# A change to a kernel

A Trainium2 kernel in raw Bass. Each change is traced through the code before it is run; then its result is given, and at the end why.

## The kernel

This version passes the check below. Parts that the changes do not touch are left out, as marked.

~~~python
from contextlib import ExitStack
import numpy as np
import concourse.bass as bass
from concourse import mybir
F32 = mybir.dt.float32
ALU = mybir.AluOpType
ACT = mybir.ActivationFunctionType
AX = mybir.AxisListType
P = 128
S = 64
C = 32
G = P // C
PX = S * S
M1 = M2 = 12
KX = 2 * M1
MODES = M1 * M2
HALF = MODES // 2
CH = 512
NCH = PX // CH
NB = 18
# ... lines 21 to 24 left out
def shape_constants():
# ... lines 26 to 29 left out
    kx = np.concatenate([np.arange(M1), np.arange(S - M1, S)]).astype(f)
# ... lines 31 to 43 left out
    for g in range(G):
        for s in range(2):
            for a2 in range(2):
                for r in range(4):
                    for b in range(4):
                        p, x = 32 * g + 16 * a2 + 4 * r + b, 16 * r + 4 * (2 * s + a2) + b
                        c, sn = np.cos(ang * x * kx), np.sin(ang * x * kx)
                        for k in range(2):
                            cols, part = slice(16 * k, 16 * k + M1), slice(M1 * k, M1 * k + M1)
                            im = slice(32 + 16 * k, 32 + 16 * k + M1)
                            dftx[p, s, 0, cols], dftx[p, s, 1, cols] = c[part], sn[part]
                            dftx[p, s, 0, im], dftx[p, s, 1, im] = -sn[part], c[part]
    idftx = np.zeros((2, 2, 32, 2, 2, P))
    for h in range(2):
        for r in range(4):
            for a in range(4):
                for b in range(4):
                    p, x = 32 * b + 16 * h + 4 * r + a, 16 * r + 4 * a + b
                    c, sn = np.cos(ang * x * kx) / S, np.sin(ang * x * kx) / S
                    for j in range(2):
                        idftx[j, 0, 0:KX, 0, h, p], idftx[j, 0, 0:KX, 1, h, p] = c, sn
                        idftx[j, 1, 0:KX, 0, h, p], idftx[j, 1, 0:KX, 1, h, p] = -sn, c
# ... lines 66 to 69 left out
    ft = np.stack([ft.real, ft.imag], 0).reshape(2, 3, 2, M1, 2, 6).transpose(2, 0, 1, 4, 3, 5)
# ... lines 71 to 86 left out
def at_least(eng, sem, value):
    if isinstance(value, int) and value <= 0:
        return
    eng.wait_ge(sem, value)
def walk(eng, n, body, head=2):
# ... lines 92 to 101 left out
        body(n - 2, 0, n // 2 - 1, False)
        body(n - 1, 1, n // 2 - 1, True)
def walk4(eng, n, body):
    for i in range(4):
        body(i, i, 0, False)
    if n > 8:
        with eng.Fori(1, n // 4 - 1) as m:
            for j in range(4):
                body(4 * m + j, j, m, False)
    for j in range(4):
        body(n - 4 + j, j, n // 4 - 1, j == 3)
class Semaphores:
    def __init__(self, ctx, nc):
        def sem(name):
            return ctx.enter_context(nc.semaphore(name))
        self.in_a = sem("in_a")
        self.in_b = sem("in_b")
        self.par_in = sem("par_in")
        self.const_in = sem("const_in")
        self.u_in0 = sem("u_in0")
        self.u_in1 = sem("u_in1")
        self.u_in2 = sem("u_in2")
        self.u_in3 = sem("u_in3")
        self.y_in0 = sem("y_in0")
        self.y_in1 = sem("y_in1")
        self.bn_done = sem("bn_done")
        self.tr_done = sem("tr_done")
        self.vt_ready = sem("vt_ready")
        self.fy_done = sem("fy_done")
        self.a_ready = sem("a_ready")
        self.t2_done = sem("t2_done")
        self.a2_ready = sem("a2_ready")
        self.fx_done = sem("fx_done")
        self.sp_ready = sem("sp_ready")
        self.sp_out0 = sem("sp_out0")
        self.sp_out1 = sem("sp_out1")
        self.w_in = sem("w_in")
        self.w_tmp = sem("w_tmp")
        self.w_fix = sem("w_fix")
        self.mix_done = sem("mix_done")
        self.mix_low = sem("mix_low")
        self.mix_high = sem("mix_high")
        self.y_out0 = sem("y_out0")
        self.y_out1 = sem("y_out1")
        self.ix_done = sem("ix_done")
        self.s_ready = sem("s_ready")
        self.tt_done = sem("tt_done")
        self.t_ready = sem("t_ready")
        self.um_done = sem("um_done")
        self.uo_ready = sem("uo_ready")
        self.st_done = sem("st_done")
        self.u_out0 = sem("u_out0")
        self.u_out1 = sem("u_out1")
        self.u_out2 = sem("u_out2")
        self.u_out3 = sem("u_out3")
        self.step = sem("step")
        self.aggr = sem("aggr")
        self.pe_step = sem("pe_step")
        self.act_step = sem("act_step")
        self.hq_done = sem("hq_done")
        self.hq_ready = sem("hq_ready")
# ... lines 163 to 168 stand in the diff
        self.ev_v = sem("ev_v")
        self.sq_done = sem("sq_done")
        self.zt_done = sem("zt_done")
        self.zed_done = sem("zed_done")
        self.zq_done = sem("zq_done")
        self.yt_ready = sem("yt_ready")
        self.pw_done = sem("pw_done")
        self.pw_ready = sem("pw_ready")
        self.range = range(self.in_a.num, self.pw_ready.num + 1)
def end_phase(nc, sems):
    nc.gpsimd.sem_clear(sems.range)
    nc.all_engine_barrier()
class Chain:
    def __init__(self, eng, sem, base=0):
        self.eng, self.sem, self.base, self.n = eng, sem, base, 0
    def then(self, ins):
        self.n += 1
        ins.then_inc(self.sem, 1)
        self.eng.wait_ge(self.sem, self.base + self.n)
def transform_y(nc, K, ps, vt):
    for t in range(2):
        for a in range(4):
            for g in range(G):
                rows = slice(C * a, C * a + C)
                rhs = vt[rows, g, :].rearrange("p (x t c) -> p t x c", t=2, c=C)[:, t]
                ins = nc.tensor.matmul(ps[C * g:C * g + C, a, :], K["dfty"][rows, t, :], rhs, start=(t == 0), stop=(t == 1))
    return ins
def transform_x(nc, K, ps, at):
    for s in range(2):
        for t in range(2):
            for j in range(2):
                for g in range(G):
                    rows = slice(C * g, C * g + C)
                    ins = nc.tensor.matmul(ps[64 * j:64 * j + 64, g, 0:6 * C], K["dftx"][rows, s, t, :],
                                           at[rows, s, :, 16 * t + 6 * j:16 * t + 6 * j + 6],
                                           start=(s == 0 and t == 0), stop=(s == 1 and t == 1))
    return ins
def turn_pixels(nc, vt, px, half, g):
    at = 1024 * g + CH * half
    return nc.vector.transpose(vt[:, g, CH * half:CH * half + CH], px[:, at:at + CH])
def turn_rows(nc, at, ps, s):
    return nc.vector.transpose(at[:, s], ps[:, 2 * s:2 * s + 2].rearrange("p a (x c) -> p c a x", c=C))
def turn_modes(nc, sp, ps, g):
    return nc.vector.transpose(sp[:, g].rearrange("p x k -> p k x"), ps[:, g, 0:6 * C].rearrange("p (c k) -> p k c", k=6))
PIECES = 8
def turn_weights(eng, w_in, done, K, k):
    w, tmp, base = K["mixw"], K["mixtmp"], 3 * PIECES * k
    eng.wait_ge(w_in, 64)
    rows = slice(64 * k + C, 64 * k + 2 * C)
    size = C * MODES // PIECES
    for t in range(PIECES):
        re, im = (w[rows, size * t:size * t + size, j] for j in range(2))
        at_least(eng, done, base + 3 * t)
        eng.tensor_copy(tmp[rows, :], re).then_inc(done, 1)
        eng.wait_ge(done, base + 3 * t + 1)
        eng.tensor_scalar(re, im, -1.0, None, ALU.mult).then_inc(done, 1)
        eng.wait_ge(done, base + 3 * t + 2)
        eng.tensor_copy(im, tmp[rows, :]).then_inc(done, 1)
    eng.wait_ge(done, base + 3 * PIECES)
def load_weights(eng, s, K, fw, layer, block):
    k = block // 2
    src = fw[k][layer].rearrange("i o x y r -> i (o x y) r")
    eng.dma_start(K["mixw"][C * block:C * block + C], src).then_inc(s.w_in, 16)
def image_phase(nc, sems, K, images, isp, fw, grid_mid):
    s = sems
    with ExitStack() as ctx:
# ... lines 235 to 240 left out
        junk = ctx.enter_context(nc.sbuf_tensor("im_junk", [P, 2, PX], F32))
        ps = ctx.enter_context(nc.psum_tensor("im_ps", [P, 2, 4, CH], F32))
        gram = K["gram"]
        block = ctx.enter_context(nc.Block())
        @block.sync
        def _(eng):
            img = images.rearrange("(g c) (r a b) y -> a c g r (b y)", g=G, r=4, a=4)
            for a in range(4):
                for g in range(G):
                    eng.dma_start(px[C * a:C * a + C, 1024 * g:1024 * g + 1024].rearrange("p (r m) -> p r m", r=4), img[a][:, g])\
                        .then_inc(s.u_in0, 16)
            for block in range(4):
                load_weights(eng, s, K, fw, 0, block)
            eng.dma_start(flat[:, :], images.rearrange("b x y -> b (x y)")).then_inc(s.in_a, 16)
            eng.dma_start(mid[:, :, :], grid_mid.rearrange("(o q) m -> o q m", o=1).broadcast_to([P, 2, PX])).then_inc(s.in_b, 16)
            eng.wait_ge(s.sp_ready, G)
            for j in range(2):
                for k in range(2):
                    for ri in range(2):
                        rows = slice(64 * j + C * ri, 64 * j + C * ri + C)
                        eng.dma_start(isp[k, ri, j].rearrange("(g c) m -> c g m", g=G),
                                      sp[rows, :, 16 * k:16 * k + M1].rearrange("p g x k -> p g (x k)")).then_inc(s.sp_out0, 16)
            eng.wait_ge(s.sp_out0, 128)
        @block.scalar
        def _(act):
            act.wait_ge(s.in_a, 16)
            nc.scalar.activation(junk[:, 1, :], flat[:, :], ACT.Square, accum_out=gram[:, 0:1]).then_inc(s.act_step, 1)
            act.wait_ge(s.act_step, 1)
            nc.scalar.activation(junk[:, 1, :], flat[:, :], ACT.Identity, accum_out=gram[:, 3:4]).then_inc(s.act_step, 1)
        @block.vector
        def _(dve):
            dve.wait_ge(s.u_in0, 16 * 16)
            for half in range(2):
                for g in range(G):
                    turn_pixels(nc, vt, px, half, g).then_inc(s.vt_ready, 1)
            dve.wait_ge(s.fy_done, 1)
            for q in range(2):
                turn_rows(nc, at, ps[:, 0], q).then_inc(s.a2_ready, 1)
            dve.wait_ge(s.fx_done, 1)
            for g in range(G):
                turn_modes(nc, sp, ps[:, 1], g).then_inc(s.sp_ready, 1)
            dve.wait_ge(s.in_a, 16)
            dve.wait_ge(s.in_b, 16)
            for q in range(2):
                at_least(dve, s.step, q)
                nc.vector.tensor_tensor_reduce(junk[:, 0, :], flat[:, :], mid[:, q, :], 1.0, 0.0, ALU.mult, ALU.add,
                                               gram[:, 1 + q:2 + q]).then_inc(s.step, 1)
            for k in range(2):
                turn_weights(dve, s.w_in, s.w_fix, K, k)
        @block.tensor
        def _(pe):
            pe.wait_ge(s.vt_ready, 2 * G)
            pe.nop(nofuse=True)
            transform_y(nc, K, ps[:, 0], vt).then_inc(s.fy_done, 1)
            pe.wait_ge(s.a2_ready, 2)
            pe.nop(nofuse=True)
            transform_x(nc, K, ps[:, 1], at).then_inc(s.fx_done, 1)
def mix_phase(nc, sems, tag, K, B, xsp, ysp, par, layer, first, last, grid_ft):
    s = sems
    NP = 8
    PB = B // NP
    with ExitStack() as ctx:
# ... lines 303 to 308 stand in the diff
        zb = ctx.enter_context(nc.psum_tensor(f"m_pz{tag}", [P, 2, 2, CH], F32))
        wv = K["mixw"][:, :, :].rearrange("p (o x y) r -> p x y r o", o=C, x=M1)
        wflat = K["mixw"][:, :, :].rearrange("p m r -> p (m r)")
        folds = 2 * C * MODES // CH
# ... lines 313 to 320 stand in the diff
                eng.wait_ge(s.s_ready, 3)
                for q in range(2):
                    for k in range(2):
                        for ri in range(2):
                            at = 64 * k + C * ri + 1
                            for j in range(2):
                                eng.dma_start(raw[at:at + 3, q, j], grid_ft[k, ri, :, j].rearrange("p (o m) -> p o m", o=1)
                                              .broadcast_to([3, PB, HALF])).then_inc(s.const_in, 16)
            for p in range(NP):
                if p >= 2:
                    eng.wait_ge(s.xm_v, p - 1)
                    eng.wait_ge(s.xm_a, p - 1)
                if first:
                    for k in range(2):
                        for ri in range(2):
                            at = 64 * k + C * ri
# ... lines 337 to 373 stand in the diff
                    act.wait_ge(s.st_done, 1)
                nc.scalar.activation(junk[:, 0, lo:CH], yb[:, nb, 0, lo:CH], ACT.Square,
                                     accum_out=acc[:, Y2 + 2 * n:Y2 + 2 * n + 1]).then_inc(s.sq_done, 1)
                if n == 0:
                    nc.scalar.activation(junk[64:P, 0, 0:P], yb[64:P, 0, 0, 0:P], ACT.Square,
# ... lines 379 to 388 stand in the diff
            ve.memset(acc[:, :], 0.0).then_inc(s.s_ready, 1)
            if first:
                for q in range(2):
                    ve.memset(raw[:, q], 0.0).then_inc(s.s_ready, 1)
                for n in range(folds):
                    dve.wait_ge(s.pw_done, n + 1)
                    ve.tensor_copy(wflat[:, CH * n:CH * n + CH], zb[:, 0, n % 2, :]).then_inc(s.pw_ready, 1)
                dve.wait_ge(s.pw_done, folds + 1)
                ve.tensor_copy(K["pwbd"][:, :], zb[:, 1, 0, 0:P]).then_inc(s.pw_ready, 1)
                dve.wait_ge(s.pw_done, folds + 2)
                ve.tensor_copy(K["pst"][:, :], zb[:, 1, 1, 0:4]).then_inc(s.pw_ready, 1)
                dve.wait_ge(s.const_in, 128 * 2)
            for p in range(NP):
# ... lines 402 to 423 stand in the diff
                if n == 1:
                    dve.wait_ge(s.step, 1)
                product(n, 0, slice(P if n == 0 else 0, CH), slice(0, P), YZ + 2 * n).then_inc(s.zt_done, 1)
                if n == 0:
                    product(n, 0, slice(0, P), slice(64, P), YZ + 2 * NB).then_inc(s.step, 1)
                    ve.tensor_copy(zc[:, :], zb[0:C, 0, 0, 0:P]).then_inc(s.step, 1)
                    dve.wait_ge(s.step, 2)
# ... lines 431 to 444 stand in the diff
                            dve.wait_ge(s.step, x)
                        ve.tensor_tensor_reduce(junk[0:64, 3, at:at + B], yo[0:64, 0, :, x], yo[0:64, 0, :, KX - x], 1.0, 0.0,
                                                ALU.mult, ALU.add, acc[0:64, PAIR + x - 1:PAIR + x]).then_inc(s.step, 1)
        @block.tensor
        def _(pe):
            if first:
                for n in range(folds):
                    at_least(pe, s.pw_ready, n - 1)
                    nc.tensor.matmul(zb[:, 0, n % 2, :], K["lift_mix"][:, :], wflat[:, CH * n:CH * n + CH],
                                     start=True, stop=True).then_inc(s.pw_done, 1)
                pe.wait_ge(s.par_in, 16 * 20)
                nc.tensor.matmul(zb[:, 1, 0, 0:P], K["lift_px"][:, :], K["wbd"][:, 0, :], start=True, stop=True).then_inc(s.pw_done, 1)
                nc.tensor.matmul(zb[:, 1, 1, 0:4], K["wbd"][:, 0, :], K["lift_st"][:, :], start=True, stop=True).then_inc(s.pw_done, 1)
                pe.wait_ge(s.pw_ready, folds + 2)
            else:
                pe.wait_ge(s.par_in, 16 * (16 if last else 20))
            zw = K["pwbd"][:, :] if first else K["wbd"][:, 0, :]
            pe.wait_ge(s.xm_v, NP)
            pe.wait_ge(s.xm_a, NP)
            pe.nop(nofuse=True)
            for n in range(NB):
                k6, xq, nb = n // 3, n % 3, n % 2
                if n >= 2:
# ... lines 468 to 474 stand in the diff
                    x = 4 * xq + x4
                    for j in range(2):
                        for r in range(2):
                            for k in range(2):
                                rows = slice(64 * k, 64 * k + 64)
                                at = 64 * j + C * r
                                ins = nc.tensor.matmul(yb[at:at + C, nb, k, P * x4:P * x4 + P], wv[rows, x, 6 * j + k6, r],
                                                       xm[rows, j, 6 * x + k6, :], start=True, stop=True)
                ins.then_inc(s.mix_done, 1)
                for j in range(2):
                    for r in range(2):
                        for k in range(2):
                            rows = slice(64 * k + C * r, 64 * k + C * r + C)
                            at = 64 * j + C * r
                            rhs = xm[rows, j].rearrange("p (x k) b -> p k x b", k=6)[:, k6, 4 * xq:4 * xq + 4]
                            ins = nc.tensor.matmul(zb[at:at + C, nb, k, :], zw[rows, rows], rhs, start=True, stop=True)
                ins.then_inc(s.zed_done, 1)
def norm_phase(nc, sems, tag, K, B, n, first, scale_bias):
    s = sems
    scale, bias = scale_bias
    inv = 1.0 / (B * PX)
    with ExitStack() as ctx:
        w = ctx.enter_context(nc.sbuf_tensor(f"n_w{tag}", [P, ACC], F32))
        t = ctx.enter_context(nc.sbuf_tensor(f"n_t{tag}", [P, 16], F32))
        st = ctx.enter_context(nc.sbuf_tensor(f"n_s{tag}", [C, 8], F32))
        ones = ctx.enter_context(nc.sbuf_tensor(f"n_1{tag}", [P, P], F32))
        ps = ctx.enter_context(nc.psum_tensor(f"n_ps{tag}", [P, CH], F32))
        block = ctx.enter_context(nc.Block())
        @block.vector
        def _(dve):
            ve = nc.vector
            c = Chain(dve, s.step)
            c.then(ve.tensor_tensor(w[:, :], K["acc"][:, :], K["wtab"][:, :], ALU.mult))
            c.then(ve.tensor_reduce(t[:, 0:1], w[:, :], AX.X, ALU.add))
            c.then(ve.bn_stats(st[:, 0:6], K["dc"][:, :]))
            c.then(ve.bn_aggr(st[:, 6:8], st[:, 0:6]))
            if first:
                gram, pst = K["gram"], K["pst"]
                c.then(ve.memset(ones[:, :], 1.0))
                c.then(ve.tensor_tensor(t[:, 1:2], gram[:, 3:4], gram[:, 3:4], ALU.mult))
                c.then(ve.scalar_tensor_tensor(out=gram[:, 0:1], in0=t[:, 1:2], scalar=-1.0 / PX, in1=gram[:, 0:1],
                                               op0=ALU.mult, op1=ALU.add))
            else:
                c.then(ve.tensor_reduce(t[:, 1:2], K["zs"][:, 0:NCH * n], AX.X, ALU.add))
                c.then(ve.tensor_tensor(t[:, 0:1], t[:, 0:1], t[:, 1:2], ALU.add))
            dve.sem_inc(s.aggr, 1)
            dve.wait_ge(s.pe_step, 1)
            width = 6 if first else 3
            c.then(ve.tensor_copy(t[:, 2:2 + width], ps[:, 0:width]))
            if first:
                c.then(ve.tensor_tensor(t[:, 9:10], pst[:, 0:1], t[:, 5:6], ALU.mult))
                for q in range(2):
                    c.then(ve.tensor_tensor(t[:, 10:11], pst[:, 1 + q:2 + q], t[:, 6 + q:7 + q], ALU.mult))
                    c.then(ve.scalar_tensor_tensor(out=t[:, 9:10], in0=t[:, 10:11], scalar=2.0, in1=t[:, 9:10],
                                                   op0=ALU.mult, op1=ALU.add))
                c.then(ve.tensor_tensor(t[:, 9:10], t[:, 9:10], pst[:, 0:1], ALU.mult))
                c.then(ve.tensor_tensor(t[:, 2:3], t[:, 2:3], t[:, 9:10], ALU.add))
                for q in range(2):
                    c.then(ve.tensor_tensor(t[:, 10:11], pst[:, 1 + q:2 + q], pst[:, 1 + q:2 + q], ALU.mult))
                    c.then(ve.tensor_scalar(t[:, 10:11], t[:, 10:11], float(B), None, ALU.mult))
                    c.then(ve.tensor_tensor(t[:, 10:11], t[:, 10:11], K["grid_sq"][:, 0:1], ALU.mult))
                    c.then(ve.tensor_tensor(t[:, 2:3], t[:, 2:3], t[:, 10:11], ALU.add))
            c.then(ve.tensor_scalar(t[:, 8:9], t[:, 2:3], inv, EPS, ALU.mult, ALU.add))
            c.then(ve.tensor_scalar(t[:, 9:10], t[:, 4:5], 1.0 / PX / PX, None, ALU.mult))
            c.then(ve.tensor_tensor(t[:, 8:9], t[:, 8:9], t[:, 9:10], ALU.add))
# ... lines 540 to 542 left out
            c.then(ve.tensor_tensor(scale, t[:, 12:13], K["bn_g"][:, 0:1], ALU.mult))
            c.then(ve.scalar_tensor_tensor(out=t[:, 13:14], in0=t[:, 3:4], scalar=1.0 / PX, in1=K["w_b"][:, 0:1],
                                           op0=ALU.mult, op1=ALU.add))
            c.then(ve.tensor_tensor(t[:, 13:14], K["w_b"][:, 0:1], t[:, 13:14], ALU.subtract))
            c.then(ve.tensor_tensor(t[:, 13:14], t[:, 13:14], scale, ALU.mult))
            c.then(ve.tensor_tensor(bias, K["bn_b"][:, 0:1], t[:, 13:14], ALU.add))
# ... lines 549 to 553 left out
        def _(pe):
            pe.wait_ge(s.aggr, 1)
            if first:
# ... lines 557 to 559 left out
def inverse_x(nc, K, ps, yt, q):
    for t in range(2):
        for h in range(2):
            for j in range(2):
                rows = slice(64 * j, 64 * j + 64)
# ... lines 565 to 573 left out
def field_phase(nc, sems, tag, K, V, ysp, xsp, n, images, fw, layer, scale_bias, rows):
    s = sems
    first, last_layer = images is not None, rows is not None
    scale, bias = scale_bias
    with ExitStack() as ctx:
# ... lines 579 to 582 left out
        ps = ctx.enter_context(nc.psum_tensor(f"p_ps{tag}", [P, 2, 4, CH], F32))
        if last_layer:
            h_img, q_w, q_b = rows
            hb = ctx.enter_context(nc.sbuf_tensor("p_h", [P, 2, 2, CH], F32))
            qbd = ctx.enter_context(nc.sbuf_tensor("p_q", [P, G], F32))
            qb = ctx.enter_context(nc.sbuf_tensor("p_qb", [P, 1], F32))
        else:
# ... lines 590 to 592 left out
            junk = ctx.enter_context(nc.sbuf_tensor(f"p_j{tag}", [P, 2, CH], F32))
# ... lines 594 to 596 left out
        loads = 8 if first else 1
        block = ctx.enter_context(nc.Block())
        @block.sync
        def _(eng):
            def store(i, b):
                eng.wait_ge(s.uo_ready, NCH * i + NCH)
                for a in range(4):
                    rows = slice(C * a, C * a + C)
                    eng.dma_start(V[i].rearrange("(g c) (a m) -> a c g m", g=G, a=4)[a],
                                  v[rows, b].rearrange("p (g m) -> p g m", g=G)).then_inc(u_out[b], 16)
            def spectrum(i, e):
                eng.wait_ge(s.sp_ready, G * i + G)
                for j in range(2):
                    for k in range(2):
                        eng.dma_start(xsp[64 * k:64 * k + 64, j, bass.ds(G * i, G)],
                                      sp[64 * j:64 * j + 64, e, :, 16 * k:16 * k + M1].rearrange("p g x k -> p g (x k)"))\
# ... lines 613 to 618 left out
            def body(i, b, r, last):
# ... lines 620 to 625 left out
                if first:
# ... lines 627 to 633 left out
                if not last_layer and isinstance(i, int) and i < 4:
                    load_weights(eng, s, K, fw, layer + 1, i)
# ... lines 636 to 643 left out
            if last_layer:
                eng.wait_ge(s.step, 1)
# ... lines 646 to 664 left out
        def _(pool):
            if not last_layer:
                for k in range(2):
                    turn_weights(pool, s.w_in, s.w_fix, K, k)
        @block.scalar
        def _(act):
            def evict(i, b, half):
                for g in range(G):
                    at = 1024 * g + CH * half
                    act.wait_ge(s.um_done, NCH * i + G * half + g + 1)
                    nc.scalar.activation(v[:, b, at:at + CH], ps[:, half if last_layer else b % 2, g, :],
                                         ACT.Identity if last_layer else ACT.Relu, bias=bias, scale=scale).then_inc(s.uo_ready, 1)
            def squares(i, e, half):
                act.wait_ge(s.zq_done, 2 * i + half + 1)
                for a in range(4):
                    at = NCH * i + 4 * half + a
                    at_least(act, s.sq_done, at - 1)
                    nc.scalar.activation(junk[:, a % 2, :], ps[:, e, a, :], ACT.Square,
# ... lines 683 to 689 left out
            def body(i, b, r, last):
# ... lines 691 to 695 left out
                else:
# ... lines 697 to 702 left out
                    if last:
# ... lines 704 to 709 left out
        def _(dve):
# ... lines 711 to 733 left out
            def body(i, b, r, last):
# ... lines 735 to 741 left out
                if not last:
# ... lines 743 to 745 left out
                if not last:
                    inverse_turn(i + 1, 0 if last_layer else e, 0)
                    inverse_turn(i + 1, 0 if last_layer else e, 1)
                if not last_layer:
                    if later:
                        modes_turn(i - 1, 1 - e, r2 if e == 1 else r2 - 1, 1 - e)
                    if last:
# ... lines 753 to 758 left out
            if last_layer:
                ve.memset(qbd[:, :], 0.0).then_inc(s.step, 1)
# ... lines 761 to 765 left out
        def _(pe):
            def pixels(i, b, r, half):
# ... lines 768 to 779 left out
                depth, weights = (4, K["pwbd"][:, :]) if first else (C, K["wbd"][:, 0, :])
                for a in range(4):
                    for g in range(G):
                        rows, at = slice(C * g, C * g + depth), 1024 * a + CH * half
                        nc.tensor.matmul(ps[C * a:C * a + C, e, g, :], weights[rows, C * g:C * g + C], v[rows, b, at:at + CH],
# ... lines 785 to 794 left out
            def channels(i, b, e, half):
# ... lines 796 to 800 left out
                for g in range(G):
                    for a in range(4):
                        rows, at = slice(C * a, C * a + C), 1024 * g + CH * half
                        ins = nc.tensor.matmul(ps[C * g:C * g + C, e, a, :], K["wbd"][rows, 1, rows], v[rows, b, at:at + CH],
# ... lines 805 to 817 left out
            def y_product(i, e, last):
                pe.wait_ge(s.vt_ready, NCH * i + NCH)
                if not last:
# ... lines 821 to 823 left out
            def project(i, b):
                pe.wait_ge(s.uo_ready, NCH * i + NCH)
                pe.nop(nofuse=True)
                for half in range(2):
                    for g in range(G):
                        at = 1024 * g + CH * half
                        ins = nc.tensor.matmul(ps[32 * g:32 * g + G, 1, half, :], qbd[:, :], v[:, b, at:at + CH], start=True, stop=True)
                ins.then_inc(s.hq_done, 1)
            def body(i, b, r, last):
# ... lines 833 to 840 left out
                if not last:
# ... lines 842 to 844 left out
                else:
                    if later:
                        x_product(i - 1, 1 - e)
                    y_product(i, e, last)
                    if last:
# ... lines 850 to 857 left out
def operator(nc, ctx, sems, d, h_img):
    B = d["x"].shape[0]
    n = B // G
    layers = d["w_w"].shape[0]
    def sb(name, shape):
        return ctx.enter_context(nc.sbuf_tensor("k_" + name, shape, F32))
    K = {
        "mixw": sb("mixw", [P, C * MODES, 2]), "mixtmp": sb("mixtmp", [P, C * MODES // PIECES]),
        "wbd": sb("wbd", [P, 2, P]), "pwbd": sb("pwbd", [P, P]), "lift_mix": sb("lift_mix", [P, P]), "pst": sb("pst", [P, 4]),
        "lift_px": sb("lift_px", [P, P]), "lift_st": sb("lift_st", [P, 4]), "gram": sb("gram", [P, 4]),
        "w_b": sb("w_b", [P, 1]), "bn_g": sb("bn_g", [P, 1]), "bn_b": sb("bn_b", [P, 1]),
        "acc": sb("acc", [P, ACC]), "dc": sb("dc", [C, P]), "zs": sb("zs", [P, NCH * n]),
# ... lines 870 to 872 left out
        K[name] = sb(name, list(d[name].shape))
# ... lines 874 to 880 left out
    par = {"w_w": d["w_w"], "w_b": d["w_b"], "bn_g": d["bn_g"], "bn_b": d["bn_b"]}
    images = d["x"].rearrange("b x y o -> b x (y o)")
    s = sems
    with nc.Block() as block:
        @block.vector
        def _(dve):
            for t in ("wbd", "lift_mix", "lift_px"):
                nc.vector.memset(K[t][:], 0.0).then_inc(s.step, 1)
        @block.sync
        def _(eng):
            for name in names:
                eng.dma_start(K[name][:], d[name]).then_inc(s.const_in, 16)
            eng.wait_ge(s.step, 3)
            with nc.allow_non_contiguous_dma("lifting weights, 128 words a piece"):
                for q in range(4):
                    rows = slice(C * q, C * q + C)
# ... lines 897 to 911 left out
    with nc.Fori(1, layers - 1) as layer:
        mix_phase(nc, s, "", K, B, xsp, ysp, par, layer, False, False, None)
# ... lines 914 to 916 left out
        field_phase(nc, s, "", K, V, ysp, xsp, n, None, fw, layer, scale_bias, None)
# ... lines 918 to 929 left out
def norm_statistics(nc, chain, st, w):
    ve = nc.vector
    me, se, mo, so = (st[:, :, j] for j in (1, 2, 4, 5))
    chain.then(ve.tensor_tensor(w[:, 0], me, mo, ALU.add))
    chain.then(ve.tensor_tensor(w[:, 1], me, mo, ALU.subtract))
    chain.then(ve.tensor_tensor(w[:, 2], se, so, ALU.add))
    chain.then(ve.tensor_scalar(w[:, 0], w[:, 0], 0.5, None, ALU.mult))
    chain.then(ve.scalar_tensor_tensor(out=w[:, 1], in0=w[:, 1], scalar=0.25, in1=w[:, 1], op0=ALU.mult, op1=ALU.mult))
    chain.then(ve.tensor_scalar(w[:, 2], w[:, 2], 1.0 / S, EPS, ALU.mult, ALU.add))
    chain.then(ve.tensor_tensor(w[:, 3], w[:, 1], w[:, 2], ALU.add))
def spread_over(ap, D):
    return ap.rearrange("p (n o) -> p n o", o=1).broadcast_to([ap.shape[0], ap.shape[1], D])
def token_norm_phase(nc, sems, W, h_img, txt, d, le_dram):
    s = sems
    h = W["e"]
    T, B, D = h.shape
    halves = (slice(0, B // 2), slice(B // 2, B))
    with ExitStack() as ctx:
# ... lines 948 to 954 left out
        def _(eng):
# ... lines 956 to 958 left out
            for j, name in enumerate(("Dx", "Dy")):
                eng.dma_start(raw[:, j], d[name].rearrange("(q p) d -> p q d", p=P)).then_inc(s.w_in, 16)
            eng.dma_start(rawe[:, :, :], d["E"].rearrange("d (q n) -> d q n", q=2)).then_inc(s.w_in, 16)
# ... lines 962 to 968 left out
        def _(pe):
            pe.wait_ge(s.w_in, 48)
# ... lines 971 to 977 left out
        def _(act):
            for g, half in enumerate(halves):
                act.wait_ge(s.aggr, 1 + g)
                nc.scalar.activation(le[:, half], h[:, half], ACT.Square).then_inc(s.act_step, 1)
# ... lines 982 to 988 left out
        def _(dve):
            ve = nc.vector
            c = Chain(dve, s.step)
# ... lines 992 to 996 left out
            for half, done in zip(halves, (s.in_a, s.in_b)):
                dve.wait_ge(done, 32)
                c.then(ve.tensor_reduce(w[:, 0, half], h[:, half], AX.X, ALU.add))
# ... lines 1000 to 1002 left out
            for g, half in enumerate(halves):
                dve.wait_ge(s.act_step, 1 + g)
                c.then(ve.tensor_reduce(w[:, 3, half], le[:, half], AX.X, ALU.add))
                c.then(ve.tensor_scalar(w[:, 3, half], w[:, 3, half], 1.0 / D, EPS, ALU.mult, ALU.add))
                dve.sem_inc(s.aggr, 1)
            for g, half in enumerate(halves):
# ... lines 1009 to 1014 left out
                c.then(ve.tensor_scalar(w2, w2, EPS, None, ALU.add))
# ... lines 1016 to 1022 left out
def update_phase(nc, sems, W, usum):
    s = sems
    T, B, D = W["e"].shape
    n, CT = B // 4, 4 * T
    with ExitStack() as ctx:
# ... lines 1028 to 1030 left out
        pt = [ctx.enter_context(nc.psum_tensor(f"up_t{b}", [D, CH], F32)) for b in range(2)]
        pu = [ctx.enter_context(nc.psum_tensor(f"up_u{b}", [P, CH], F32)) for b in range(4)]
        pr = [ctx.enter_context(nc.psum_tensor(f"up_r{b}", [1, CH], F32)) for b in range(2)]
        block = ctx.enter_context(nc.Block())
        @block.tensor
        def _(pe):
# ... lines 1037 to 1043 left out
            def body(i, par, r, last):
# ... lines 1045 to 1058 left out
                if last:
# ... lines 1060 to 1062 left out
        def _(pool):
            def body(i, par, r, last):
# ... lines 1065 to 1068 left out
        def _(act):
            def body(i, par, r, last):
# ... lines 1071 to 1076 left out
        def _(dve):
# ... lines 1078 to 1080 left out
            def body(i, par, r, last):
# ... lines 1082 to 1086 left out
                if last:
# ... lines 1088 to 1094 left out
def decay_phase(nc, sems, usum, coef):
    s = sems
    B, T = usum.shape
    with ExitStack() as ctx:
# ... lines 1099 to 1110 left out
        def _(dve):
            ve = nc.vector
            c = Chain(dve, s.step)
# ... lines 1114 to 1117 left out
            for sweep in range(5):
                c.then(ve.scalar_tensor_tensor(out=sm[:, 1:T], in0=sg[:, 0:T - 1], scalar=DECAY, in1=us[:, 1:T],
                                               op0=ALU.mult, op1=ALU.add))
                c.then(ve.tensor_scalar(sg[:, :], sm[:, :], 1e12, 1.0, ALU.mult, ALU.min))
            c.then(ve.scalar_tensor_tensor(out=sm[:, 1:T], in0=sg[:, 0:T - 1], scalar=DECAY, in1=us[:, 1:T],
                                           op0=ALU.mult, op1=ALU.add))
# ... lines 1124 to 1137 left out
def attention_phase(nc, sems, W, h_img, txt, coef, le_dram, e2t_dram):
    s = sems
    T, B, D = W["e"].shape
    NB = 8
    n, HT, CT = B // NB, 4 * T, NB * T
    READ, VALUE, ROW = (slice(NB * j, NB * j + NB) for j in range(3))
    NORM = 8
    with ExitStack() as ctx:
# ... lines 1146 to 1160 left out
        ps_s = [ctx.enter_context(nc.psum_tensor(f"at_ps{b}", [T, CH], F32)) for b in range(2)]
        ps_a = ctx.enter_context(nc.psum_tensor("at_pa", [T, CH], F32))
        ps_t = [ctx.enter_context(nc.psum_tensor(f"at_pt{b}", [T, CH], F32)) for b in range(2)]
        ps_y = [ctx.enter_context(nc.psum_tensor(f"at_py{b}", [P, CH], F32)) for b in range(2)]
        ps_v = ctx.enter_context(nc.psum_tensor("at_pv", [T, CH], F32))
# ... lines 1166 to 1168 left out
        def valid(step):
            return not isinstance(step, int) or 0 <= step < n
# ... lines 1171 to 1192 left out
        def _(pool):
            gp = nc.gpsimd
            def scale(j, par, r):
                pool.wait_ge(cf_in[par], 32 * r + 32)
                for q in range(2):
                    xq = W["x"][:, q, bass.ds(CT * j, CT)]
                    gp.tensor_tensor(xq, xq, cf[:, par, 0, :], ALU.mult).then_inc(s.a_ready, 1)
            def body(k, par, r):
                j = k - 2
                if valid(j):
                    pool.wait_ge(s.step, NORM * (k + 1))
# ... lines 1204 to 1210 left out
                if valid(j):
                    pool.wait_ge(h_in[1 - par], 32 * (r + par))
                    pool.wait_ge(s.hq_done, 2 * j + 2)
                    gp.tensor_tensor(hb[:, 1 - par], hb[:, 1 - par], vn[:, :, :], ALU.add).then_inc(s.hq_ready, 1)
# ... lines 1215 to 1220 left out
        def _(act):
            def body(k, par, r):
                act.wait_ge(s.aggr, k + 1)
                nc.scalar.activation(w[:, par, 4], w[:, par, 3], ACT.Sqrt).then_inc(s.act_step, 1)
                if valid(k):
                    at_least(act, s.mix_done, 4 * k)
                    for q in range(2):
                        act.wait_ge(s.t2_done, 2 * k + q + 1)
                        nc.scalar.copy(lat[:, HT * q:HT * q + HT], ps_t[q][0:D, 0:HT]).then_inc(s.a2_ready, 1)
                j = k - 2
                if valid(j):
                    act.wait_ge(s.hq_ready, j + 1)
                    nc.scalar.copy(W["h2"][:, bass.ds(NB * j, NB), :], hb[:, par]).then_inc(s.uo_ready, 1)
                    at_least(act, e_out[par], 16 * (r - 1))
                    for q in range(2):
                        act.wait_ge(s.tt_done, 2 * j + q + 1)
                        nc.scalar.copy(e2t[:, par, HT * q:HT * q + HT], ps_t[q][0:D, 0:HT]).then_inc(s.t_ready, 1)
# ... lines 1238 to 1240 left out
                    nc.scalar.copy(W["gate"][:, bass.ds(NB * j, NB), :], logits.rearrange("p (b e) -> p b e", b=NB))\
# ... lines 1242 to 1246 left out
        def _(dve):
            ve = nc.vector
            def stats(src, cols):
                for b in range(NB):
                    ve.bn_stats(st[:, cols.start + b, :], src[:, b, :]).then_inc(s.st_done, 1)
# ... lines 1252 to 1255 left out
            def norm(src, out, par, cols, sem, j):
                ve.tensor_tensor(out[:, :, :], src, spread_over(w[:, par, 0, cols], D), ALU.subtract).then_inc(sem, 1)
                dve.wait_ge(sem, 2 * j + 1)
                ve.tensor_tensor(out[:, :, :], out[:, :, :], spread_over(w[:, par, 5, cols], D), ALU.mult)\
                    .then_inc(sem, 1)
            def scan(j, par):
                for q in range(2):
                    dve.wait_ge(s.a_ready, 2 * j + q + 1)
                    at_least(dve, s.ix_done, j - 1)
                    ve.tensor_tensor_scan(x[:, par, q, :], cf[:, par, 1, :], W["x"][:, q, bass.ds(CT * j, CT)], 0.0,
                                          ALU.mult, ALU.add).then_inc(s.bn_done, 1)
# ... lines 1267 to 1273 left out
            def outputs(k, par, q):
                for hh in range(2):
                    cols = slice(HT * hh, HT * hh + HT)
                    dve.wait_ge(s.mix_done, 4 * k + 2 * q + hh + 1)
                    ve.scalar_tensor_tensor(out=y[:, q, cols], in0=ps_y[hh][:, 0:HT], scalar=0.0,
                                            in1=x[:, par, q, cols], op0=ALU.max, op1=ALU.mult).then_inc(s.mix_low, 1)
            def body(k, par, r):
# ... lines 1281 to 1291 left out
                c = Chain(dve, s.step, NORM * k)
# ... lines 1293 to 1389 left out
def gate_phase(nc, sems, W, d, gates):
    s = sems
    T, B, D = W["e"].shape
    E = 8
    with ExitStack() as ctx:
        def sb(name, shape):
            return ctx.enter_context(nc.sbuf_tensor("g_" + name, shape, F32))
        p, q, first, tmp = (sb(x, [T, B, E]) for x in ("p", "q", "first", "tmp"))
# ... lines 1398 to 1403 left out
        pt = [ctx.enter_context(nc.psum_tensor(f"g_pt{b}", [P, CH], F32)) for b in range(2)]
        pb = [ctx.enter_context(nc.psum_tensor(f"g_pb{b}", [T, CH], F32)) for b in range(4)]
# ... lines 1406 to 1416 left out
        def _(eng):
            eng.dma_start(b2s[:, :], d["b2s"].rearrange("(o d) -> o d", o=1).broadcast_to([T, D])).then_inc(s.in_a, 16)
            eng.wait_ge(s.w_fix, 1)
            for b in range(16):
                eng.dma_start(b2[E * b:E * b + E, b, :], d["b2p"]).then_inc(s.w_in, 16)
# ... lines 1422 to 1431 left out
        def _(pe):
            pe.wait_ge(s.w_in, 256)
# ... lines 1434 to 1445 left out
        def _(dve):
            ve = nc.vector
            c = Chain(dve, s.step)
# ... lines 1449 to 1455 left out
            c.then(ve.tensor_reduce(m[:, 0, :], p[:, :, :], AX.X, ALU.add))
            c.then(ve.reciprocal(m[:, 1, :], m[:, 0, :]))
            c.then(ve.tensor_tensor(p[:, :, :], p[:, :, :], per_token(1), ALU.mult))
            for k in range(2):
# ... lines 1460 to 1465 left out
                if k == 0:
                    c.then(ve.tensor_copy(first[:, :, :], tmp[:, :, :]))
                    c.then(ve.scalar_tensor_tensor(out=p[:, :, :], in0=q[:, :, :], scalar=-2.0, in1=p[:, :, :],
                                                   op0=ALU.mult, op1=ALU.add))
            c.then(ve.tensor_tensor(tmp[:, :, :], tmp[:, :, :], first[:, :, :], ALU.add))
            c.then(ve.tensor_tensor(m[:, 0, :], m[:, 2, :], m[:, 3, :], ALU.add))
# ... lines 1472 to 1476 left out
            c.then(ve.tensor_tensor(h2[:, :, :], h2[:, :, :],
                                    b2s[:, :].rearrange("p (o d) -> p o d", o=1).broadcast_to([T, B, D]), ALU.add))
            for t in range(B // 16):
# ... lines 1480 to 1483 left out
                for hh in range(2):
                    rows = h2[:, 16 * t + 8 * hh:16 * t + 8 * hh + 8, :]
                    ve.tensor_tensor(rows, rows, pb[2 * (t % 2) + hh][:, :].rearrange("p (b d) -> p b d", b=8), ALU.add)\
                        .then_inc(s.st_done, 1)
def expert_phase(nc, sems, W, d, out, e2t_dram, gates):
    s = sems
    T, B, D = W["e"].shape
    E, NB = 8, 4
# ... lines 1492 to 1494 left out
    with ExitStack() as ctx:
# ... lines 1496 to 1506 left out
        ps_h = [ctx.enter_context(nc.psum_tensor(f"x_ph{b}", [P, CH], F32)) for b in range(4)]
        ps_e = [ctx.enter_context(nc.psum_tensor(f"x_pe{b}", [P, CH], F32)) for b in range(2)]
        ps_r = ctx.enter_context(nc.psum_tensor("x_pr", [T, CH], F32))
# ... lines 1510 to 1512 left out
        def _(eng):
            for half in range(2):
                rows = slice(D * half, D * half + D)
                eng.dma_start(w1[rows, 0, :], d["W1s"]).then_inc(s.w_in, 16)
                eng.dma_start(w1[rows, 1:, :], d["W1p"].rearrange("e d f -> d e f")).then_inc(s.w_in, 16)
# ... lines 1518 to 1523 left out
            def body(i, par, r, last):
# ... lines 1525 to 1539 left out
        def _(act):
# ... lines 1541 to 1548 left out
            def body(i, par, r, last):
# ... lines 1550 to 1558 left out
        def _(dve):
# ... lines 1560 to 1564 left out
            def rows(i, par, r):
# ... lines 1566 to 1568 left out
                ve.tensor_tensor(res[:, par], W["h2"][:, bass.ds(NB * i, NB), :],
                                 ps_r[:, 0:NB * D].rearrange("p (b d) -> p b d", b=NB), ALU.add).then_inc(s.uo_ready, 1)
            def body(i, par, r, last):
# ... lines 1572 to 1581 left out
                if last:
# ... lines 1583 to 1586 left out
        def _(pe):
            def hidden(i, par, r, e):
# ... lines 1589 to 1593 left out
                for half in range(2):
                    rows = slice(D * half, D * half + D)
# ... lines 1596 to 1615 left out
            def body(i, par, r, last):
# ... lines 1617 to 1625 left out
                if last:
# ... lines 1627 to 1630 left out
            pe.wait_ge(s.w_in, 64)
            pe.wait_ge(s.const_in, 32)
            walk(pe, n, body)
def tokens(nc, ctx, sems, d, h_img, out):
    B, L, D = d["txt"].shape
# ... lines 1636 to 1643 left out
    W = {"gate": sb("gate", [T, B, 8]), "Wr": sb("Wr", [D, 8]), "eye": sb("eye", [P, P]), "h2": sb("h2", [T, B, D])}
# ... lines 1645 to 1669 left out
    B = d["x"].shape[0]
# ... lines 1671 to 1685 left out
    B, L, D = inputs["txt"].shape
# ... lines 1687 to 1696 left out
~~~

## The check

Each version is built for the chip and then run in the instruction-level simulator with its race detector on. The run must end, and the outputs must be finite and agree with the reference within bounds. A version can fail by a data race, a semaphore race, a deadlock, NaN or inf, wrong values, a read of memory that it has not written, or a refusal by the build. The simulator fills memory that was never written with NaN and refuses most reads of bytes that still belong to an earlier tile.

## Change 1, to the kernel above

~~~diff
--- before.py
+++ after.py
@@ -163,6 +163,7 @@
         self.hq_out0 = sem("hq_out0")
         self.hq_out1 = sem("hq_out1")
         self.yo_zero = sem("yo_zero")
+        self.yo_ready = sem("yo_ready")
         self.xm_a = sem("xm_a")
         self.xm_v = sem("xm_v")
         self.ev_a = sem("ev_a")
@@ -303,6 +304,7 @@
         raw = ctx.enter_context(nc.sbuf_tensor(f"m_raw{tag}", [P, 2, 2, PB, HALF], F32))
         xm = ctx.enter_context(nc.sbuf_tensor(f"m_x{tag}", [P, 2, HALF, B], F32))
         yo = ctx.enter_context(nc.sbuf_tensor(f"m_y{tag}", [P, 2, B, 32], F32))
+        yx = ctx.enter_context(nc.sbuf_tensor(f"m_yx{tag}", [P, 2, 2, CH], F32))
         junk = ctx.enter_context(nc.sbuf_tensor(f"m_j{tag}", [P, 4, CH], F32))
         zc = ctx.enter_context(nc.sbuf_tensor(f"m_z{tag}", [C, P], F32))
         yb = ctx.enter_context(nc.psum_tensor(f"m_py{tag}", [P, 2, 2, CH], F32))
@@ -313,8 +315,6 @@
         acc, dc = K["acc"], K["dc"]
         x_in, y_out = [s.in_a, s.in_b], [s.y_out0, s.y_out1]
         block = ctx.enter_context(nc.Block())
-        def zcols(buf, x, rows):
-            return buf[rows, :, x:x + 4].rearrange("p b x -> p x b")
         @block.sync
         def _(eng):
             if first:
@@ -337,37 +337,49 @@
                             eng.dma_start(raw[at:at + 1, p % 2], xsp[k, ri:ri + 1, :, PB * p:PB * p + PB]).then_inc(x_in[p % 2], 16)
                 else:
                     eng.dma_start(raw[:, p % 2], xsp[:, :, PB * p:PB * p + PB]).then_inc(x_in[p % 2], 16)
+                if p == 1:
+                    for g in range(G):
+                        rows = slice(C * g, C * g + C)
+                        eng.dma_start(K["wbd"][rows, 0, rows], par["w_w"][layer]).then_inc(s.par_in, 16)
+            for g in range(G):
+                rows = slice(C * g, C * g + C)
+                if not last:
+                    eng.dma_start(K["wbd"][rows, 1, rows], par["w_w"][layer + 1]).then_inc(s.par_in, 16)
+                for name in ("w_b", "bn_g", "bn_b"):
+                    eng.dma_start(K[name][rows, :], par[name][layer].rearrange("(c o) -> c o", o=1)).then_inc(s.par_in, 16)
+            eng.wait_ge(s.par_in, 16 * (16 if last else 20))
             for k6 in range(6):
-                eng.wait_ge(s.ev_a, 3 * k6 + 3)
-                eng.wait_ge(s.ev_v, 3 * k6 + 3)
+                eng.wait_ge(s.yo_ready, 3 * k6 + 3)
                 eng.dma_start(ysp[k6], yo[:, k6 % 2]).then_inc(y_out[k6 % 2], 16)
             eng.wait_ge(s.y_out0, 48)
             eng.wait_ge(s.y_out1, 48)
         @block.gpsimd
         def _(pool):
             nc.gpsimd.memset(yo[:, :, :, KX:32], 0.0).then_inc(s.yo_zero, 1)
+            pool.wait_ge(s.yo_zero, 1)
+            for n in range(NB):
+                k6, xq, nb = n // 3, n % 3, n % 2
+                pool.wait_ge(s.ev_a, n + 1)
+                pool.wait_ge(s.ev_v, n + 1)
+                if n == 6:
+                    pool.wait_ge(s.step, 15)
+                if xq == 0 and k6 >= 2:
+                    pool.wait_ge(y_out[k6 % 2], 16 * (k6 // 2))
+                nc.gpsimd.tensor_copy(yo[:, k6 % 2, :, 0:KX].rearrange("p b (k x) -> p k x b", k=2)[:, :, 4 * xq:4 * xq + 4, :],
+                                      yx[:, nb].rearrange("p k (x b) -> p k x b", b=B)).then_inc(s.yo_ready, 1)
         @block.scalar
         def _(act):
-            for g in range(G):
-                rows = slice(C * g, C * g + C)
-                act.dma_start(K["wbd"][rows, 0, rows], par["w_w"][layer]).then_inc(s.par_in, 16)
-                if not last:
-                    act.dma_start(K["wbd"][rows, 1, rows], par["w_w"][layer + 1]).then_inc(s.par_in, 16)
-                for name in ("w_b", "bn_g", "bn_b"):
-                    act.dma_start(K[name][rows, :], par[name][layer].rearrange("(c o) -> c o", o=1)).then_inc(s.par_in, 16)
             if first:
                 act.wait_ge(s.const_in, 128 * 2)
             for p in range(NP):
                 act.wait_ge(x_in[p % 2], (64 if first else 16) * (p // 2 + 1))
                 nc.scalar.copy(xm[:, 1, :, PB * p:PB * p + PB], raw[:, p % 2, 1].rearrange("p b m -> p m b")).then_inc(s.xm_a, 1)
             act.wait_ge(s.s_ready, 1)
-            act.wait_ge(s.yo_zero, 1)
             for n in range(NB):
                 k6, xq, nb = n // 3, n % 3, n % 2
                 act.wait_ge(s.mix_done, n + 1)
-                if xq == 0 and k6 >= 2:
-                    act.wait_ge(y_out[k6 % 2], 16 * (k6 // 2))
-                nc.scalar.copy(zcols(yo[:, k6 % 2], 4 * xq, slice(0, P)), yb[:, nb, 0].rearrange("p (x b) -> p x b", b=B)).then_inc(s.ev_a, 1)
+                at_least(act, s.yo_ready, n - 1)
+                nc.scalar.copy(yx[:, nb, 0], yb[:, nb, 0]).then_inc(s.ev_a, 1)
                 lo = P if n == 0 else 0
                 at_least(act, s.sq_done, 2 * n - 1)
                 if n == 1:
@@ -379,10 +391,8 @@
                                          accum_out=acc[64:P, Y2 + 2 * NB:Y2 + 2 * NB + 1]).then_inc(s.st_done, 1)
                 at_least(act, s.sq_done, 2 * n)
                 act.wait_ge(s.ev_v, n + 1)
-                nc.scalar.activation(junk[:, 1, :].rearrange("p (x b) -> p x b", b=B),
-                                     zcols(yo[:, k6 % 2], M1 + 4 * xq, slice(0, P)), ACT.Square,
+                nc.scalar.activation(junk[:, 1, :], yx[:, nb, 1], ACT.Square,
                                      accum_out=acc[:, Y2 + 2 * n + 1:Y2 + 2 * n + 2]).then_inc(s.sq_done, 1)
-            act.wait_ge(s.par_in, 16 * (16 if last else 20))
         @block.vector
         def _(dve):
             ve = nc.vector
@@ -402,22 +412,15 @@
                 dve.wait_ge(x_in[p % 2], (64 if first else 16) * (p // 2 + 1))
                 ve.tensor_copy(xm[:, 0, :, PB * p:PB * p + PB], raw[:, p % 2, 0].rearrange("p b m -> p m b")).then_inc(s.xm_v, 1)
             dve.wait_ge(s.s_ready, 1)
-            dve.wait_ge(s.yo_zero, 1)
             def product(n, k, cols, rows, at):
-                nb, q = n % 2, cols.start // P
-                x = M1 * k + 4 * (n % 3) + q
-                count = (cols.stop - cols.start) // P
-                yv = yo[rows, (n // 3) % 2, :, x:x + count].rearrange("p b x -> p x b")
-                return ve.tensor_tensor_reduce(junk[rows, 2 + k, cols].rearrange("p (x b) -> p x b", b=B),
-                                               zb[rows, nb, k, cols].rearrange("p (x b) -> p x b", b=B), yv,
+                nb = n % 2
+                return ve.tensor_tensor_reduce(junk[rows, 2 + k, cols], zb[rows, nb, k, cols], yx[rows, nb, k, cols],
                                                1.0, 0.0, ALU.mult, ALU.add, acc[rows, at:at + 1])
             for n in range(NB):
                 k6, xq, nb = n // 3, n % 3, n % 2
                 dve.wait_ge(s.mix_done, n + 1)
-                if xq == 0 and k6 >= 2:
-                    dve.wait_ge(y_out[k6 % 2], 16 * (k6 // 2))
-                ve.tensor_copy(zcols(yo[:, k6 % 2], M1 + 4 * xq, slice(0, P)), yb[:, nb, 1].rearrange("p (x b) -> p x b", b=B))\
-                    .then_inc(s.ev_v, 1)
+                at_least(dve, s.yo_ready, n - 1)
+                ve.tensor_copy(yx[:, nb, 1], yb[:, nb, 1]).then_inc(s.ev_v, 1)
                 dve.wait_ge(s.zed_done, n + 1)
                 dve.wait_ge(s.ev_a, n + 1)
                 at_least(dve, s.zt_done, 2 * n - 1)
@@ -431,14 +434,15 @@
                     ve.tensor_tensor_reduce(dc[:, :], zc[:, :], zc[:, :], 1.0, 0.0, ALU.mult, ALU.add,
                                             acc[0:C, DCZ + first:DCZ + first + 1]).then_inc(s.step, 1)
                     dve.wait_ge(s.step, 3)
-                    ve.tensor_tensor(dc[:, :], zc[:, :], yo[0:C, 0, :, 0], ALU.add).then_inc(s.step, 1)
+                    ve.tensor_tensor(dc[:, :], zc[:, :], yx[0:C, 0, 0, 0:P], ALU.add).then_inc(s.step, 1)
                 dve.wait_ge(s.ev_v, n + 1)
                 at_least(dve, s.zt_done, 2 * n)
-                if n == 3:
+                if n == 5:
                     dve.wait_ge(s.step, 15)
                 product(n, 1, slice(0, CH), slice(0, P), YZ + 2 * n + 1).then_inc(s.zt_done, 1)
-                if n == 2:
-                    dve.wait_ge(s.zt_done, 6)
+                if n == 4:
+                    dve.wait_ge(s.zt_done, 10)
+                    dve.wait_ge(s.yo_ready, 3)
                     for x in range(1, M1):
                         at = B * ((x - 1) % 4)
                         if x > 4:
@@ -468,7 +472,7 @@
                     pe.wait_ge(s.zt_done, 2 * (n - 1))
                     pe.wait_ge(s.sq_done, 2 * (n - 1))
                 if n == 2:
-                    pe.wait_ge(s.step, 2)
+                    pe.wait_ge(s.step, 4)
                     pe.wait_ge(s.st_done, 1)
                 pe.nop(nofuse=True)
                 for x4 in range(4):
~~~

### Trace

1. The diff, hunk by hunk.
 - Semaphores: `yo_ready` is added between `in_a` and `pw_ready`.
 - Buffers: `yx` [P,2,2,CH] is added in SBUF, and the helper `zcols` goes.
 - Sync: the `par_in` DMAs arrive here. Four `wbd[..,0,..]` loads sit at `p == 1`; the rest follow the `p` loop, then a wait. The `ysp` store now waits on `yo_ready`.
 - Pool: it waits on its memset, then copies `yx` into `yo` for 18 values of n.
 - Scalar: the DMAs and the final `par_in` wait go. The copy and Square use `yx`.
 - Vector: the copy and products use `yx`; the pair sums move from n=2 to n=4; the wait for `step` 15 moves from n=3 to n=5.
 - Tensor: at n=2 the wait becomes `step` 4.

2. Space. B is 128, because `zb` holds 4 x by B in CH=512. In the mix phase, `raw` is 18432 bytes, `xm` 73728, `yo` 32768, `yx` 8192, `junk` 8192 and `zc` 512, which makes 141824. `mixw` and `mixtmp` add 36864 and 2304, giving 180992 against about 212992 usable. The printed K tensors left are about a kilobyte or less each. The full total cannot be formed because some shapes are left out. PSUM is unchanged: `yb` and `zb` fill 8 banks.

3. Semaphore range. `self.range` runs from `in_a.num` to `pw_ready.num`, and `yo_ready` is created between them, so `sem_clear` covers it.

4. Pool copy legality. Source and destination are both SBUF, fp32, 128 partitions, with three free dims (k 2, x 4, b 128). The output view steps 12, 1 and 32 elements, inside a row of 32 columns per b. GpSimd touches no PSUM here. The operand is legal.

5. Does `yx` get overwritten while still read? Take n=2, slot 0. Scalar waits for `mix_done` 3 and `yo_ready` 1, so Pool's read of n=0 has ended. Tensor issued n=2 only after `zt_done` 2 and `sq_done` 2, so the products and Squares of n=0 are over. The `dc` addition now reads `yx[0:C,0,0,0:P]` and is the fourth `step`, which `pe.wait_ge(s.step, 4)` covers. At n=17, `mix_done` 18 implies `zt_done` 32 and `sq_done` 32, and `yo_ready` 16 is waited for. Vector's write of half 1 has the same chain. The slot is safe.

6. Is `yo` complete for the pair sums, and not overwritten early? At n=4 Vector waits for `yo_ready` 3, so columns 0 to 23 of buffer 0 are written. The sums give 11 increments after the 4 of n=0, hence 15. Pool waits for `step` 15 at n=6, when it first rewrites buffer 0, as well as for `y_out0` 16. `junk[.,3]` is free after `zt_done` 10 and is reused at n=5 behind `step` 15. Pool's copy needs only `ev_a` and `ev_v`, both raised before the sums, so no cycle arises there.

7. Stores. Block k6 waits for `yo_ready` 3*k6+3; Pool at k6=2 waits for `y_out0` 16, raised by the store of k6=0. This makes progress if sync ever reaches the k6 loop.

8. Now the moved DMAs: does sync reach them without needing them itself? Total `par_in` when not last is 4 + 4 * 4 = 20 DMAs, or 320. After the move, only the four at `p == 1` precede the `p >= 2` waits. So `par_in` stands at 64 when sync comes to p=2, where it executes `eng.wait_ge(s.xm_v, p - 1)`, that is `xm_v` 1, and `xm_a` 1. The other 16 DMAs stand after the whole p loop.

9. Who raises `xm_v`? Vector does, in its own p loop, by `ve.tensor_copy(xm[:, 0, ...])`. With `first` set, the lines before that loop are the folds, then `dve.wait_ge(s.pw_done, folds + 1)` and `dve.wait_ge(s.pw_done, folds + 2)`. The increments past `folds` (2*32*144/512 = 18) come from the `lift_px` and `lift_st` matmuls on Tensor.

10. What does Tensor wait for? After 18 fold matmuls, which need only `pw_ready` up to 16, it executes `pe.wait_ge(s.par_in, 16 * 20)`, then issues the `lift_px` matmul. Its value is 320, and `par_in` is 64. So Tensor waits for the 16 DMAs behind sync's p loop, sync at p=2 waits for `xm_v` 1 from Vector, and Vector waits for `pw_done` 19 from Tensor. The cycle has three engines and holds on every schedule.

11. Could some other line raise `par_in`? Scalar's DMAs were the previous source, and their block is removed. They were issued before any wait on Scalar, so the old form had no such cycle. The printed lines show no other increment inside this phase, and `end_phase` clears the range. The call with `first` true is among the left-out operator lines, but the loop covers layers 1 to layers-2 with `first` False, and `pwbd` is filled only under `first`, so layer 0 takes this path.

12. Non-first layers: Tensor waits for `par_in` before its main loop, while Vector's `xm` copies need only `x_in`. Sync finishes the p loop and then issues the DMAs. No cycle is there, but layer 0 runs first.

13. Does anything fail before the stall? Up to it, the phase does two rounds of `raw` loads, memsets, the fold matmuls and the `wbd` half-0 loads. Those loads have no reader until Tensor passes `par_in` 320. Scalar copies rounds 0 and 1 into `xm` and then waits for round 2. No new unordered access shows in that stretch.

14. Weighing: the buffer hand-over through `yx` and `yo_ready` holds. The moved parameter loads close a certain cycle in the first mix phase: sync at `xm_v` 1, Vector at `pw_done` 19, Tensor at `par_in` 320. The forecast is a deadlock.

Verdict before the run: it deadlocks (chance of passing: 3 in 100).

### Result

The version deadlocked.

~~~text
DeadlockException: Deadlock detected!
simulate(): machine quiescent with 21 timeline(s) still parked — deadlock:
  core 0 I-1004: parked on SemWait { wait: SyncWait { sync_type: semaphore, id: 102, ant_name: Some("par_in"), wait_mode: sem_ge_imm, wait_value: Some(320), wait_reg: None }, receive_overhead_ns: 29 }
  core 0 I-409: parked on SemWait { wait: SyncWait { sync_type: semaphore, id: 151, ant_name: Some("xm_v"), wait_mode: sem_ge_imm, wait_value: Some(1), wait_reg: None }, receive_overhead_ns: 0 }
  core 0 I-480: parked on SemWait { wait: SyncWait { sync_type: semaphore, id: 152, ant_name: Some("ev_a"), wait_mode: sem_ge_imm, wait_value: Some(1), wait_reg: None }, receive_overhead_ns: 8 }
  core 0 I-546: parked on SemWait { wait: SyncWait { sync_type: semaphore, id: 100, ant_name: Some("in_a"), wait_mode: sem_ge_imm, wait_value: Some(128), wait_reg: None }, receive_overhead_ns: 8 }
[cut]
~~~

## Trying a fix

Step 10 found this fault: I-1004 waits for `par_in` 320 and I-409 for `xm_v` 1, two of its three waits; the rest of the message is cut. A repair must issue all parameter loads before sync's first `p >= 2` wait; the `p == 1` block keeps them behind two raw loads.

~~~diff
--- before.py
+++ after.py
@@ -342,10 +342,8 @@
                         rows = slice(C * g, C * g + C)
                         eng.dma_start(K["wbd"][rows, 0, rows], par["w_w"][layer]).then_inc(s.par_in, 16)
-            for g in range(G):
-                rows = slice(C * g, C * g + C)
-                if not last:
-                    eng.dma_start(K["wbd"][rows, 1, rows], par["w_w"][layer + 1]).then_inc(s.par_in, 16)
-                for name in ("w_b", "bn_g", "bn_b"):
-                    eng.dma_start(K[name][rows, :], par[name][layer].rearrange("(c o) -> c o", o=1)).then_inc(s.par_in, 16)
+                        if not last:
+                            eng.dma_start(K["wbd"][rows, 1, rows], par["w_w"][layer + 1]).then_inc(s.par_in, 16)
+                        for name in ("w_b", "bn_g", "bn_b"):
+                            eng.dma_start(K[name][rows, :], par[name][layer].rearrange("(c o) -> c o", o=1)).then_inc(s.par_in, 16)
             eng.wait_ge(s.par_in, 16 * (16 if last else 20))
             for k6 in range(6):
~~~

All 20 loads (16 when `last`) are issued before sync can wait for `xm_v` or `xm_a`, so Tensor reaches `lift_px` and Vector its `xm` copies. Counts and SBUF space stay the same. The remaining risk lies in code the deadlock hid: the `yx` slots, the Pool copy into `yo`, and the pair sums at n=4. Their waits appear complete for reads and rewrites, so a pass is likely. Chance of passing: 88 in 100.

The patched version passed the check.

The run confirms that the cycle is gone and that the `yx` hand-over passes; the patched version was not run on a chip. The patch cures the fault and adds no wait, but gives up issuing 16 loads after the `p` loop. "must issue all parameter loads" holds only while the loads stay on sync and Tensor waits for 320: `lift_px` needs four, and Scalar's queue could issue them as before. With `first`, "two raw loads" are two rounds of four DMAs. No further place shows.

## Why change 1 failed

The rule comes from the code: a wait is met only if its increments do not lie behind a wait that depends on it. Before the change, the parameter DMAs stood first in Scalar's block, ahead of its waits, so Tensor's full count lay behind no wait of any engine. By the code, a chip would hang in the same circular wait; not run.

The trace in hindsight. The forecast was right. Steps 8 to 10 decided it and hold. Step 13 also foresaw Scalar waiting for round 2, which the parked `in_a` 128 (64 * 2) matches. Recounted against the code: 18 folds, 4 + 16 = 20 DMAs, 4 + 11 = 15 `step` increments, 141824 and 180992 bytes. The patched version keeps the `yx` and `yo_ready` hand-over of steps 4 to 7, and the check passes with it. Step 2's full space total and step 11's first call rested on left-out lines; the build settles the first, and the parked `in_a` 128 the second, since without `first` that wait never exceeds 64. Step 12 on the non-first layers of the failing version stays not run.

To carry over. When DMA issues move from one engine's queue to another that has waits, count how many increments are issued before each of those waits, and follow whether that wait depends, through the other engines, on a wait for a higher count, separately for each path such as `first`.
